# A change to a kernel

A Trainium2 kernel in raw Bass. Each change is traced through the code before it is run; then its result is given, and at the end why.

## The inputs

From the reference program:

~~~python
kernel_name = 'mk_adaln_d2_jaxref_r8_6ee58f'
~~~

The reference program's inputs, by name, type and shape:

~~~text
L0_attn_x_bld: float32 [32, 256, 128]
L0_attn_Wq: float32 [128, 16, 64]
L0_attn_Wkv_down: float32 [128, 32]
L0_attn_Wk_up: float32 [32, 16, 64]
L0_attn_Wv_up: float32 [32, 16, 64]
L0_attn_Wout: float32 [16, 64, 128]
L0_ffn_sg_w: float32 [256, 128]
L0_ffn_su_w: float32 [256, 128]
L0_ffn_sd_w: float32 [128, 256]
L0_ffn_router_w: float32 [8, 128]
L0_ffn_routing_bias: float32 [8]
L0_ffn_wg: float32 [8, 256, 128]
L0_ffn_wu: float32 [8, 256, 128]
L0_ffn_wd: float32 [8, 128, 256]
L0_c: float32 [32, 128]
L0_wmod: float32 [128, 768]
L1_attn_W_z: float32 [128, 128]
L1_attn_W_params: float32 [96, 128]
L1_attn_conv_w: float32 [128, 1, 4]
L1_attn_W_dt: float32 [128, 64]
L1_attn_b_dt: float32 [128]
L1_attn_A_log: float32 [128, 16]
L1_attn_D: float32 [128]
L1_attn_W_out: float32 [128, 128]
L1_ffn_W_r: float32 [128, 128]
L1_ffn_W_k: float32 [128, 128]
L1_ffn_W_v: float32 [128, 128]
L1_ffn_mu_r: float32 [128]
L1_ffn_mu_k: float32 [128]
L1_c: float32 [32, 128]
L1_wmod: float32 [128, 768]
~~~

## The kernel

This version passes the check below. Parts that the changes do not touch are left out, as marked.

~~~python
from contextlib import ExitStack
import concourse.bass as bass
from concourse import mybir
P = 128
SEQ = 256
# ... lines 6 to 12 stand in the diff
PAIRS = HEADS // 2
GROUPS = HEADS // 4
NEXP = 8
NALL = NEXP + 1
NST = 16
RDT = 64
TAPS = 4
# ... lines 20 to 26 left out
AX = mybir.AxisListType.X
ds = bass.ds
SH_A, SC_A, GA, SH_B, SC_B, GB = range(6)
class Shared:
    pass
def constants(nc, ctx, S):
    def sb(name, shape, dt=F32):
        return ctx.enter_context(nc.sbuf_tensor(name, shape, dt))
    S.mod = [sb("mod0", [P, 6, NSEQ + PAD]), sb("mod1", [P, 6, NSEQ + PAD])]
    S.meanw = sb("meanw", [P, P])
    S.center = sb("center", [P, P])
    S.ident = sb("ident", [P, P])
    S.identb = sb("identb", [P, P], BF16)
    S.eps = sb("eps", [P, 1])
    S.spare = sb("spare", [P, 8])
def constants_and_modulation(nc, w, S, loads):
    with ExitStack() as loc:
        def lsb(name, shape, dt=F32):
            return loc.enter_context(nc.sbuf_tensor(name, shape, dt))
# ... lines 46 to 51 left out
        sem = lambda n: loc.enter_context(nc.semaphore(n))
        loaded, silu_done, mod_done, filled, gate_step = map(
            sem, ["loaded", "silu_done", "mod_done", "filled", "gate_step"])
        S.spent_from = loaded.num
        with nc.Block() as block:
            @block.sync
            def _(sp):
                for l in range(2):
                    sp.dma_start(cT[l][:], w[f"c{l}"]).then_inc(loaded, 16)
                    sp.dma_start(wmod[l][:], w[f"wmod{l}"]).then_inc(loaded, 16)
                for sem_loaded, dst, src in loads:
                    sp.dma_start(dst, src).then_inc(sem_loaded, 16)
            @block.scalar
            def _(act):
                act.wait_ge(loaded, 64)
                for l in range(2):
                    nc.scalar.activation(sc[l][:], cT[l][:], ACT.Silu).then_inc(silu_done, 1)
# ... lines 69 to 77 left out
            def _(pool):
# ... lines 79 to 85 left out
                nc.gpsimd.affine_select(out=S.ident[:], in_=S.ident[:], compare_op=ALU.not_equal, fill=1.0,
                                        base=0, pattern=[[-1, P]], channel_multiplier=1).then_inc(filled, 1)
# ... lines 88 to 115 left out
    sb = lambda name, shape: ctx.enter_context(nc.sbuf_tensor(name, shape, F32))
    S.wq = sb("wq", [HD, HEADS, P])
    S.wku = sb("wku", [HD, HEADS, LD])
    S.wvu = sb("wvu", [HD, HEADS, LD])
    S.wo = sb("wo", [HD, HEADS, P])
    S.wlat = sb("wlat", [P, 3, LD])
    return ([(S.wq[:], w["wqT"]), (S.wku[:], w["wkuT"]), (S.wvu[:], w["wvuT"]), (S.wo[:], w["wo"])]
            + [(S.wlat[:, r, :], w["wlat"]) for r in range(3)])
def attention(nc, w, S):
    with ExitStack() as ctx:
        def sb(name, shape, dt=F32):
            return ctx.enter_context(nc.sbuf_tensor(name, shape, dt))
# ... lines 128 to 136 left out
        lnv = sb("lnv", [P, SEQ])
        rstd = sb("rstd", [P, SEQ])
        H = sb("H", [P, 2, SEQ])
# ... lines 140 to 152 left out
        psQ, psC, psM, psY = pb("psQ", 1), pb("psC", 1), pb("psM", 1), pb("psY", 1)
        with ExitStack() as pre:
            sem = lambda n: pre.enter_context(nc.semaphore(n))
# ... lines 156 to 204 left out
        S.spent = range(S.spent_from, nm_out.num + 1)
# ... lines 206 to 208 left out
        mod = S.mod[0]
        with nc.Block() as block:
# ... lines 211 to 217 left out
                def var(n):
                    pe.wait_ge(sq_done, n + 1)
                    nc.tensor.matmul(psM[:, 0:SEQ], S.meanw[:], sq[:], start=True, stop=True).then_inc(var_done, 1)
# ... lines 221 to 383 left out
                def square(n):
                    act.wait_ge(xc_done, n + 1)
                    nc.scalar.activation(sq[:], xc[:], ACT.Square).then_inc(sq_done, 1)
                def inv_std(n):
                    act.wait_ge(var_done, n + 1)
                    nc.scalar.activation(lnv[:], psM[:, 0:SEQ], ACT.Ln, bias=S.eps[:, 0:1]).then_inc(lnv_done, 1)
                    act.wait_ge(lnv_done, n + 1)
                    nc.scalar.activation(rstd[:], lnv[:], ACT.Exp, scale=-0.5).then_inc(rstd_done, 1)
# ... lines 392 to 454 left out
            def _(pool):
                def causal(n, p):
                    pool.wait_ge(exp_done, n * PAIRS + (p + 1 + EXP0))
                    near = prob[:, p % 4, :].rearrange("p (b k q) -> p b k q", b=3, k=2)[:, 0:3:2, :, :]
                    nc.gpsimd.affine_select(out=near, in_=near, compare_op=ALU.is_ge, fill=zero, base=0,
                                            pattern=[[0, 2], [0, 2], [1, P]], channel_multiplier=-1
# ... lines 461 to 466 left out
            def _(dve):
# ... lines 468 to 471 left out
                def normalize(n, par):
# ... lines 473 to 477 left out
                def latent_lo(n, par):
                    dve.wait_ge(lat_hi, n + 1)
                    rows = slice(LD, 2 * LD)
# ... lines 481 to 507 left out
                def residual(n):
                    dve.wait_ge(y_done, n + 1)
                    x = S.X[:, ds(n * SEQ, SEQ)]
                    nc.vector.scalar_tensor_tensor(x, psY[:, 0:SEQ], mod[:, GA, ds(n, 1)], x, ALU.mult, ALU.add
                                                   ).then_inc(x_done, 1)
# ... lines 513 to 532 left out
                def step(n, par, left=2):
# ... lines 534 to 562 left out
MT = 512
NT = TOK // MT
SPT = MT // SEQ
UNITS = 2 * NALL
LEAD = 4
SUB = MT // P
def moe_weights(nc, ctx, w, S):
    sb = lambda name, shape: ctx.enter_context(nc.sbuf_tensor(name, shape, F32))
    S.raw = [sb(n, [P, NALL, 2, P]) for n in ("rawG", "rawU")]
    S.WD = sb("WD", [P, NALL, 2, P])
    S.router = sb("router", [P, NEXP])
    S.rbias = sb("rbias", [P, SUB, NEXP])
# ... lines 575 to 580 left out
CAP = TOK + MT
BLOCKS = 2 * TOK // MT + NEXP
EMPTY = NEXP * CAP
ALLROWS = EMPTY + NEXP * MT
WORK = BLOCKS
SLOT, WEIGHT = P, P + 1
ROWW = P + 2
# ... lines 588 to 590 left out
def moe(nc, w, S):
    rows_in = nc.dram_tensor("rows_in", [ALLROWS, ROWW], F32, kind="Internal").ap()
    rows_out = nc.dram_tensor("rows_out", [OUTROWS, P], F32, kind="Internal").ap()
    with ExitStack() as ctx:
        def sb(name, shape, dt=F32):
            return ctx.enter_context(nc.sbuf_tensor(name, shape, dt))
        raw = S.raw + [S.WD]
        I32 = mybir.dt.int32
        W = sb("W_m", [P, NALL, 3, 2, 2, P], F32R)
        base = sb("base_m", [P, NEXP])
        ends = sb("ends_m", [P, NEXP], I32)
        block_e = sb("block_e", [P, WORK + 4], I32)
        block_r = sb("block_r", [P, WORK + 4], I32)
        with ExitStack() as plan:
            plan_sb = lambda name, shape, dt=F32: plan.enter_context(nc.sbuf_tensor(name, shape, dt))
            T = Shared()
            T.upto = plan_sb("upto", [P, NEXP, NEXP])
            T.limit = plan_sb("limit", [P, NEXP, NT])
            T.jj = plan_sb("jj", [P, WORK + 4])
# ... lines 610 to 624 stand in the diff
        def pb(name, n):
            return ctx.enter_context(nc.psum_tensor(name, [P, n, 512], F32))
        bias = S.rbias
        tri = sb("tri", [P, NEXP, NEXP])
        before = sb("before", [P, P], BF16)
# ... lines 630 to 648 stand in the diff
        pr = sb("pr", [P, SUB, NEXP])
        beats = sb("beats", [P, SUB, NEXP, NEXP])
        ties = sb("ties", [P, SUB, NEXP, NEXP])
        rank = sb("rank", [P, SUB, NEXP])
        mask = sb("mask_m", [P, 2, SUB, NEXP], BF16)
        away = sb("away", [P, 2, SUB, NEXP])
# ... lines 655 to 662 left out
        psX, psM, psT = pb("psX_m", 1), pb("psM_m", 1), pb("psT_m", 2)
        psG, psU, psY = pb("psG_m", 1), pb("psU_m", 1), pb("psY_d", 1)
        psR = pb("psR_m", 1)
        with ExitStack() as pre:
            sem = lambda n: pre.enter_context(nc.semaphore(n))
            high_w, filled = map(sem, ["m_high", "m_filled"])
# ... lines 669 to 675 stand in the diff
                    nc.gpsimd.memset(tri[:], 1.0)
                    nc.gpsimd.memset(T.upto[:], 1.0)
                    nc.gpsimd.memset(before[:], 1.0)
                    nc.gpsimd.memset(every[:], 1.0)
                    for e in range(NEXP):
                        nc.gpsimd.memset(T.off[:, e:e + 1], float(e * CAP))
                    nc.gpsimd.tensor_copy(look[:, 0:P], S.ident[:]).then_inc(filled, 1)
                    pool.wait_ge(filled, 1)
                    nc.gpsimd.tensor_copy(slots[:], number[:])
                    nc.gpsimd.tensor_copy(T.jj[:], T.jint[:])
                    nc.gpsimd.tensor_copy(T.limit[:], T.limint[:])
                    nc.gpsimd.affine_select(out=tri[:], in_=tri[:], compare_op=ALU.is_ge, fill=0.0, base=-1,
                                            pattern=[[1, NEXP], [-1, NEXP]], channel_multiplier=0)
                    nc.gpsimd.affine_select(out=T.upto[:], in_=T.upto[:], compare_op=ALU.is_ge, fill=0.0, base=0,
                                            pattern=[[1, NEXP], [-1, NEXP]], channel_multiplier=0)
                    nc.gpsimd.affine_select(out=before[:], in_=before[:], compare_op=ALU.is_ge, fill=0.0, base=-1,
                                            pattern=[[1, P]], channel_multiplier=-1).then_inc(filled, 1)
                    pool.wait_ge(filled, 2)
                    pool.wait_ge(S.loaded_moe, S.count_moe)
                    nc.gpsimd.tensor_copy(base[:], T.off[:])
                    nc.gpsimd.tensor_copy(look[:, P:], S.router[:])
                @block.scalar
# ... lines 698 to 722 stand in the diff
            @block.tensor
            def _(pe):
                def centered(t, first=False):
                    if not first:
                        pe.wait_ge(xn_done, t)
                    nc.tensor.matmul(psX[:, 0, :], S.center[:], S.X[:, ds(t * MT, MT)], start=True, stop=True
                                     ).then_inc(xc_done, 1)
                def var(t):
                    pe.wait_ge(sq_done, t + 1)
                    nc.tensor.matmul(psM[:, 0, :], S.meanw[:], sq[:], start=True, stop=True).then_inc(var_done, 1)
                def token_rows(t, par, first=False):
                    pe.wait_ge(h_done, t + 1)
# ... lines 735 to 741 left out
                    last.then_inc(tok_done, 1)
                def counts(t, par):
                    pe.wait_ge(route, t * ROUTE + ROUTE)
                    pe.wait_ge(place, t * PLACE + PLACE0)
# ... lines 746 to 756 left out
                def up(t, par, h, first=False):
                    if h == 0:
                        pe.wait_ge(lo_done, t + 1)
                    if not first:
                        pe.wait_ge(t_done, t * 2 + h)
# ... lines 762 to 767 left out
                def down(t, par, first=False):
                    if not first:
                        pe.wait_ge(x_done, t)
                    for h in range(2):
                        pe.wait_ge(tl_done, t * 2 + h + 1)
                        wh, wl = W[:, NEXP, 2, 0, h, :], W[:, NEXP, 2, 1, h, :]
                        nc.tensor.matmul(psY[:, 0, :], wl, th[:, par, h, :], start=(h == 0), stop=False)
# ... lines 775 to 802 stand in the diff
                    act.wait_ge(xc_done, t + 1)
# ... lines 804 to 812 stand in the diff
                        act.wait_ge(sent[at_t], sends * 16 * 2 * SUB)
                    for k in range(2):
                        nc.scalar.copy(HT[:, at_t, k, :, 0:P].rearrange("p (b c) x -> p b c x", b=2),
                                       halves(psT[:, :, 0:2 * (P + NEXP)])[:, :, :, 0:P])
                    nc.scalar.copy(HT[:, at_t, :, :, SLOT], slots[:, ds(t * SUB, SUB), :].rearrange("p s k -> p k s")
                                   ).then_inc(ht_done, 1)
                def exp_logits(t):
                    act.wait_ge(lg_done, t + 1)
                    nc.scalar.activation(elg[:], lg[:], ACT.Exp, scale=-1.0).then_inc(pr_done, 1)
                def high_part(t, par):
                    act.wait_ge(h_done, t + 1)
# ... lines 824 to 872 stand in the diff
                    for s in range(SUB):
                        for k in range(2):
                            nc.gpsimd.indirect_dma_start(
                                rows_in[:, :], bass.IndirectOffsetOnAxis(ap=idx[:, t % 4, k, s:s + 1], axis=0),
                                HT[:, t % 4, k, s, :], None).then_inc(sent[t % 4], 16)
                for i in range(4):
# ... lines 879 to 906 stand in the diff
                    for s in range(SPT):
                        x = S.X[:, ds((t * SPT + s) * SEQ, SEQ)]
                        last = nc.vector.scalar_tensor_tensor(x, psY[:, 0, s * SEQ:(s + 1) * SEQ],
                                                              mod[:, GB, ds(t * SPT + s, 1)], x, ALU.mult, ALU.add)
                    last.then_inc(x_done, 1)
                def add_bias(t, first=False):
# ... lines 913 to 915 left out
                    nc.vector.tensor_tensor(lg[:].rearrange("p (b c) e -> p b c e", b=2),
                                            halves(psT[:, :, 0:2 * (P + NEXP)])[:, :, :, P:],
                                            bias[:].rearrange("p (b c) e -> p b c e", b=2), ALU.add).then_inc(lg_done, 1)
                def choose(t, par):
# ... lines 920 to 922 left out
                    nc.vector.tensor_scalar(elg[:], elg[:], 1.0, None, ALU.add).then_inc(route, 1)
# ... lines 924 to 932 left out
                    nc.vector.tensor_tensor(beats[:], beats[:], ties[:], ALU.add).then_inc(route, 1)
                    dve.wait_ge(route, t * ROUTE + 5)
                    nc.vector.tensor_reduce(rank[:], beats[:], AX, ALU.add).then_inc(route, 1)
# ... lines 936 to 946 left out
                def rows(t, par, at_t):
                    dve.wait_ge(count_done, t + 1)
                    dve.wait_ge(place, t * PLACE + PLACE0)
                    nc.vector.tensor_tensor(at[:], psR[:, 0, 0:SUB * NEXP].rearrange("p (s e) -> p s e", s=SUB),
                                            base[:].unsqueeze(1).broadcast_to(shape4), ALU.add).then_inc(place, 1)
                    dve.wait_ge(place, t * PLACE + PLACE0 + 1)
                    nc.vector.tensor_tensor(base[:], base[:], psR[:, 0, SUB * NEXP:(SUB + 1) * NEXP], ALU.add
                                            ).then_inc(place, 1)
                    nc.vector.tensor_tensor(low[:], at[:], away[:, par, :, :], ALU.add)
                    nc.vector.tensor_tensor(high[:], at[:], away[:, par, :, :], ALU.subtract).then_inc(place, 1)
                    dve.wait_ge(place, t * PLACE + PLACE0 + 3)
                    nc.vector.tensor_reduce(dest[:, 0, :], low[:], AX, ALU.min)
                    nc.vector.tensor_reduce(dest[:, 1, :], high[:], AX, ALU.max).then_inc(place, 1)
                    dve.wait_ge(place, t * PLACE + PLACE0 + 4)
                    dve.wait_ge(ht_done, t + 1)
                    nc.vector.tensor_copy(idx[:, at_t, :, :], dest[:]).then_inc(place, 1)
                    for k in range(2):
                        last = nc.vector.tensor_tensor(hit[:, k, :, :], at[:],
                                                       dest[:, k, :].unsqueeze(2).broadcast_to(shape4), ALU.is_equal)
                    last.then_inc(place, 1)
                    dve.wait_ge(place, t * PLACE + PLACE0 + 6)
                    nc.vector.tensor_tensor(hit[:], hit[:], wt[:, par, :, :].unsqueeze(1).broadcast_to([P, 2, SUB, NEXP]),
                                            ALU.mult).then_inc(place, 1)
# ... lines 970 to 1063 stand in the diff
            return ctx.enter_context(nc.sbuf_tensor(name, shape, dt))
        def pb(name, n):
            return ctx.enter_context(nc.psum_tensor(name, [P, n, 512], F32))
        wgu = sb("wgu", [P, 2, 2, 2, 2, P], F32R)
        wdn = sb("wdn", [P, 2, 2, 2, P], F32R)
        rows = sb("rows_b", [P, 4, SUB, ROWW])
        slot = sb("slot_b", [P, 4, SUB], mybir.dt.int32)
# ... lines 1071 to 1073 left out
        sg = sb("sg_b", [P, 2, MT])
        tt = sb("tt_b", [P, 2, MT])
        th = sb("th_b", [P, 2, 2, MT], F32R)
        tl = sb("tl_b", [P, 2, 2, MT], F32R)
        yc = sb("yc_b", [P, MT])
        yr = sb("yr_b", [P, 2, SUB, P])
        psI, psG, psU, psY, psO = pb("psI", 1), pb("psG", 2), pb("psU", 2), pb("psY_m", 1), pb("psO", 1)
        names = ["in_done", "hi_done", "lo_done", "gu_done", "silu_done", "t_done", "th_done", "tl_done",
                 "down_done", "yc_done", "out_done", "yr_done", "wgu_done", "wdn_done", "slot_done"]
        (in_done, hi_done, lo_done, gu_done, silu_done, t_done, th_done, tl_done,
         down_done, yc_done, out_done, yr_done, wgu_done, wdn_done, slot_done) = [
             ctx.enter_context(nc.semaphore("e_" + n)) for n in names]
        got = [ctx.enter_context(nc.semaphore(f"e_got{i}")) for i in range(4)]
        put = [ctx.enter_context(nc.semaphore(f"e_put{i}")) for i in range(2)]
# ... lines 1088 to 1092 left out
        with nc.Block() as block:
# ... lines 1094 to 1120 left out
            def _(pe):
# ... lines 1122 to 1128 left out
                def up(b, u, h, first=False):
# ... lines 1130 to 1140 left out
                def down(b, u):
# ... lines 1142 to 1223 left out
                def gate_up(b, h, first=False):
                    dve.wait_ge(silu_done, b * 2 + h + 1)
                    if not first:
                        dve.wait_ge(tl_done, b * 2 + h - 1)
                    nc.vector.tensor_tensor(tt[:, h, :], sg[:, h, :], psU[:, h, :], ALU.mult).then_inc(t_done, 1)
                def product_low(b, u, h):
                    dve.wait_ge(th_done, b * 2 + h + 1)
                    nc.vector.tensor_tensor(tl[:, u % 2, h, :], tt[:, h, :], th[:, u % 2, h, :], ALU.subtract
                                            ).then_inc(tl_done, 1)
# ... lines 1233 to 1270 left out
        def sb(name, shape, dt=F32):
            return ctx.enter_context(nc.sbuf_tensor(name, shape, dt))
# ... lines 1273 to 1275 left out
        sum_done, x_done = [ctx.enter_context(nc.semaphore("c_" + n)) for n in ("sum_done", "x_done")]
        took = [ctx.enter_context(nc.semaphore(f"c_took{i}")) for i in range(DEEP)]
        mod = S.mod[0]
        with nc.Block() as block:
            @block.sync
            def _(sp):
                for t in range(NT):
                    if t >= DEEP:
                        sp.wait_ge(sum_done, t - DEEP + 1)
                    sp.dma_start(routed[:, t % DEEP, :, :, :], rows_out[2 * t * MT:2 * (t + 1) * MT, :].rearrange(
                        "(s p k) c -> p s k c", p=P, k=2)).then_inc(took[t % DEEP], 16)
# ... lines 1287 to 1314 left out
    sb = lambda name, shape: ctx.enter_context(nc.sbuf_tensor(name, shape, F32))
    S.wz = sb("wz", [P, P])
    S.wdd = sb("wdd", [P, P])
    S.wc = sb("wc", [P, 8, NST])
    S.wdt = sb("wdt", [P, P])
    S.wout = sb("wout_s", [P, P])
    S.conv = sb("conv", [P, TAPS])
    S.bdt = sb("bdt", [P, 1])
    S.dskip = sb("dskip", [P, 1])
    S.alog = sb("alog", [P, NST])
# ... lines 1325 to 1330 left out
        def sb(name, shape, dt=F32):
            return ctx.enter_context(nc.sbuf_tensor(name, shape, dt))
# ... lines 1333 to 1344 left out
        xn = sb("xn_s", [P, MT])
        sq = sb("sq_s", [P, MT])
        lnv = sb("lnv_s", [P, MT])
        rstd = sb("rstd_s", [P, MT])
        H = sb("H_s", [P, SPT, TAPS - 1 + SEQ])
# ... lines 1350 to 1354 left out
        part = sb("part_s", [P, SPT * ROW])
# ... lines 1356 to 1374 left out
        psX, psM, psC, psY, psD = pb("psX_s", 1), pb("psM_s", 1), pb("psC_s", 2), pb("psY_s", 2), pb("psD_s", 2)
# ... lines 1376 to 1411 left out
                def _(act):
                    act.wait_ge(S.loaded_mamba, S.count_mamba)
                    nc.scalar.activation(ea[:], alog[:], ACT.Exp).then_inc(expd, 1)
# ... lines 1415 to 1417 left out
                    def after(ins):
                        n[0] += 1
                        ins.then_inc(vstep, 1)
                        dve.wait_ge(vstep, n[0])
# ... lines 1422 to 1447 left out
                def _(pe):
                    pe.wait_ge(vstep, 5)
                    nc.tensor.transpose(psM[0:4 * NST, 0, 0:P], cs4[:].rearrange("p r n -> p (r n)"), S.ident[:])
                    nc.tensor.matmul(psX[:, 0, 0:NST], onesq[:], is_small[:], start=True, stop=True).then_inc(made, 1)
# ... lines 1452 to 1464 left out
        mod = S.mod[1]
# ... lines 1466 to 1470 left out
                def centered(t, first=False):
                    if not first:
                        pe.wait_ge(sz_done, t)
                    nc.tensor.matmul(psX[:, 0, :], S.center[:], S.X[:, ds(t * MT, MT)],
                                     start=True, stop=True).then_inc(xc_done, 1)
                def var(t, first=False):
                    pe.wait_ge(sq_done, t + 1)
                    if not first:
                        pe.wait_ge(gd_done, t - 1)
                    nc.tensor.matmul(psM[:, 0, :], S.meanw[:], sq[:], start=True, stop=True).then_inc(var_done, 1)
# ... lines 1481 to 1552 left out
                def square(t):
                    act.wait_ge(xc_done, t + 1)
                    nc.scalar.activation(sq[:], psX[:, 0, :], ACT.Square).then_inc(sq_done, 1)
                def inv_std(t):
                    act.wait_ge(var_done, t + 1)
                    nc.scalar.activation(lnv[:], psM[:, 0, :], ACT.Ln, bias=S.eps[:, 0:1]).then_inc(lnv_done, 1)
                    act.wait_ge(lnv_done, t + 1)
                    nc.scalar.activation(rstd[:], lnv[:], ACT.Exp, scale=-0.5).then_inc(rstd_done, 1)
# ... lines 1561 to 1703 left out
                def normalize(t):
                    dve.wait_ge(rstd_done, t + 1)
                    nc.vector.tensor_tensor(xn[:], psX[:, 0, :], rstd[:], ALU.mult).then_inc(xn_done, 1)
# ... lines 1707 to 1797 left out
    sb = lambda name, shape: ctx.enter_context(nc.sbuf_tensor(name, shape, F32))
    S.wr, S.wk, S.wv = sb("wr_r", [P, P]), sb("wk_r", [P, P]), sb("wv_r", [P, P])
    S.mu = sb("mu", [P, 2])
# ... lines 1801 to 1804 left out
        def sb(name, shape, dt=F32):
            return ctx.enter_context(nc.sbuf_tensor(name, shape, dt))
# ... lines 1807 to 1812 left out
        lnv = sb("lnv_r", [P, MT])
        rstd = sb("rstd_r", [P, MT])
        xn = sb("xn_r", [P, MT])
        H = sb("H_r", [P, SPT, 1 + SEQ])
# ... lines 1817 to 1826 left out
        psX, psM, psR, psK, psV = pb("psX_r", 2), pb("psM_r", 1), pb("psR_r", 2), pb("psK_r", 1), pb("psV_r", 1)
        with nc.Block() as block:
            @block.vector
            def _(dve):
                nc.vector.memset(H[:, :, 0:1], 0.0)
                nc.vector.memset(one[:], 1.0)
                dve.wait_ge(S.loaded_rwkv, S.count_rwkv)
                nc.vector.tensor_scalar(nmu[:], mu[:], -1.0, 1.0, ALU.mult, ALU.add)
# ... lines 1835 to 1841 left out
        mod = S.mod[1]
        with nc.Block() as block:
            @block.sync
            def _(sp):
                with nc.sync.Fori(0, NT) as n:
                    sp.wait_ge(x_done, n + 1)
                    sp.dma_start(S.out[:, ds(n * MT, MT)], S.X[:, ds(n * MT, MT)]).then_inc(stored, 16)
                sp.wait_ge(stored, 16 * NT)
            @block.tensor
            def _(pe):
                def centered(t, par):
                    pe.wait_ge(xn_done, t - 1 + XN0)
                    nc.tensor.matmul(psX[:, par, :], S.center[:], S.X[:, ds(t * MT, MT)],
                                     start=True, stop=True).then_inc(xc_done, 1)
                def var(t):
                    pe.wait_ge(sq_done, t + 1)
                    pe.wait_ge(lnv_done, t + LV0)
                    nc.tensor.matmul(psM[:, 0, :], S.meanw[:], sq[:], start=True, stop=True).then_inc(var_done, 1)
# ... lines 1860 to 1883 left out
                def square(t, par):
                    act.wait_ge(xc_done, t + 1)
                    nc.scalar.activation(sq[:], psX[:, par, :], ACT.Square).then_inc(sq_done, 1)
# ... lines 1887 to 1889 left out
                def inv_std(t):
                    act.wait_ge(lnv_done, t + 1 + LV0)
                    nc.scalar.activation(rstd[:], lnv[:], ACT.Exp, scale=-0.5).then_inc(rstd_done, 1)
# ... lines 1893 to 1950 left out
                def normalize(t, par):
                    dve.wait_ge(rstd_done, t + 1)
                    nc.vector.tensor_tensor(xn[:], psX[:, par, :], rstd[:], ALU.mult).then_inc(xn_done, 1)
# ... lines 1954 to 2001 left out
    S = Shared()
    S.out = out
    sem = lambda name: ctx.enter_context(nc.semaphore(name))
    with ExitStack() as ctx:
        S.X = ctx.enter_context(nc.sbuf_tensor("X", [P, TOK + PAD * SEQ], F32))
        S.loaded_x = [sem("loaded_x0"), sem("loaded_x1")]
        S.loaded_att, S.loaded_moe, S.loaded_mamba, S.loaded_rwkv = map(
            sem, ["loaded_att", "loaded_moe", "loaded_mamba", "loaded_rwkv"])
        moe_loads, mamba_loads, rwkv_loads = (moe_weights(nc, ctx, w, S), mamba_weights(nc, ctx, w, S),
                                              rwkv_weights(nc, ctx, w, S))
        S.count_moe, S.count_mamba, S.count_rwkv = (16 * len(moe_loads), 16 * len(mamba_loads),
                                                    16 * len(rwkv_loads))
# ... lines 2014 to 2033 left out
    down = lambda a: np.ascontiguousarray(np.moveaxis(np.swapaxes(a, -1, -2).reshape(a.shape[:-2] + (2, P, P)), -2, 0))
# ... lines 2035 to 2065 left out
~~~

## The check

Each version is built for the chip and then run in the instruction-level simulator with its race detector on. The run must end, and the outputs must be finite and agree with the reference within bounds. A version can fail by a data race, a semaphore race, a deadlock, NaN or inf, wrong values, a read of memory that it has not written, or a refusal by the build. The simulator fills memory that was never written with NaN and refuses most reads of bytes that still belong to an earlier tile.

## Change 1, to the kernel above

~~~diff
--- before.py
+++ after.py
@@ -6,7 +6,7 @@
 NSEQ = 32
 TOK = NSEQ * SEQ
 FIRST = 4 * SEQ
-PAD = 8
+PAD = 6
 HEADS = 16
 LD = 32
 HD = 64
@@ -610,15 +610,21 @@
             T.jint = plan_sb("jint", [P, WORK + 4], I32)
             T.limint = plan_sb("limint", [P, NEXP, NT], I32)
             T.off = plan_sb("off_m", [P, NEXP])
-            T.zeros = plan_sb("zeros_b", [P, SUB, P])
-            T.tails = plan_sb("tails", [P, 2 * NEXP, SUB, 2])
+            T.tails = plan_sb("tails", [P, NEXP, SUB, ROWW])
+            T.ends_e = plan_sb("ends_e", [P, NEXP, SUB, 2])
+            T.cnt = plan_sb("cnt_b", [P, NEXP])
+            T.more = plan_sb("more", [P, NEXP, NT])
+            T.nb = plan_sb("nb", [P, NEXP])
+            T.cum3 = plan_sb("cum3", [P, NEXP, NEXP])
+            T.cum = plan_sb("cum", [P, NEXP])
+            T.past = plan_sb("past", [P, WORK + 4, NEXP])
+            T.ej, T.skip, T.rj, T.part = [plan_sb(n, [P, WORK + 4]) for n in ("ej", "skip_b", "rj", "part_b")]
             T.spill = plan_sb("spill", [P, 2 * NEXP, SUB], I32)
             T.cleared = plan.enter_context(nc.semaphore("b_cleared"))
-            dispatch(nc, w, S, rows_in, raw, W, base, T)
-            plan_blocks(nc, S, rows_in, base, ends, block_e, block_r, T)
+            dispatch(nc, w, S, rows_in, raw, W, base, ends, block_e, block_r, T)
         expert_blocks(nc, S, rows_in, rows_out, W, block_e, block_r)
     combine(nc, S, rows_out)
-def dispatch(nc, w, S, rows_in, raw, W, base, T):
+def dispatch(nc, w, S, rows_in, raw, W, base, ends, block_e, block_r, T):
     with ExitStack() as ctx:
         def sb(name, shape, dt=F32):
             return ctx.enter_context(nc.sbuf_tensor(name, shape, dt))
@@ -630,19 +636,17 @@
         every = sb("every", [P, P], BF16)
         look = sb("look", [P, P + NEXP])
         sq = sb("sq_m", [P, MT])
-        lnv = sb("lnv_m", [P, MT])
         rstd = sb("rstd_m", [P, MT])
-        xn = sb("xn_m", [P, MT])
         H = sb("H_m", [P, 2, MT])
         Hh = sb("Hh_m", [P, 2, MT], F32R)
         Hl = sb("Hl_m", [P, 2, MT], F32R)
-        sg = sb("sg_m", [P, 2, MT])
-        tt = sb("tt_m", [P, 2, MT])
+        sg = sb("sg_m", [P, MT])
+        tt = sb("tt_m", [P, MT])
         th = sb("th_m", [P, 2, 2, MT], F32R)
         tl = sb("tl_m", [P, 2, 2, MT], F32R)
         HT = sb("HT_m", [P, 4, 2, SUB, ROWW])
-        number = sb("number", [P, (NT + 4) * SUB, 2], mybir.dt.int32)
-        slots = sb("slots", [P, (NT + 4) * SUB, 2])
+        number = sb("number", [P, NT * SUB, 2], mybir.dt.int32)
+        slots = sb("slots", [P, NT * SUB, 2])
         idx = sb("idx_m", [P, 4, 2, SUB], mybir.dt.int32)
         lg = sb("lg", [P, SUB, NEXP])
         elg = sb("elg", [P, SUB, NEXP])
@@ -669,7 +673,8 @@
             with nc.Block() as block:
                 @block.gpsimd
                 def _(pool):
-                    nc.gpsimd.iota(number[:], pattern=[[2 * P, (NT + 4) * SUB], [1, 2]], base=0, channel_multiplier=2)
+                    nc.gpsimd.sem_clear(S.spent)
+                    nc.gpsimd.iota(number[:], pattern=[[2 * P, NT * SUB], [1, 2]], base=0, channel_multiplier=2)
                     nc.gpsimd.iota(T.spill[:], pattern=[[MT, 2 * NEXP], [P, SUB]], base=DUMP, channel_multiplier=1)
                     nc.gpsimd.iota(T.jint[:], pattern=[[1, WORK + 4]], base=0, channel_multiplier=0)
                     nc.gpsimd.iota(T.limint[:], pattern=[[0, NEXP], [MT, NT]], base=0, channel_multiplier=0)
@@ -698,25 +703,32 @@
                 def _(act):
                     act.wait_ge(S.loaded_moe, S.count_moe)
                     for i, t in enumerate(raw):
-                        nc.scalar.copy(W[:, :, i, 0, :, :], t[:]).then_inc(high_w, 1)
+                        nc.scalar.copy(W[:, NEXP, i, 0, :, :], t[:, NEXP, :, :]).then_inc(high_w, 1)
                 @block.vector
                 def _(dve):
                     for i, t in enumerate(raw):
                         dve.wait_ge(high_w, i + 1)
-                        nc.vector.tensor_tensor(W[:, :, i, 1, :, :], t[:], W[:, :, i, 0, :, :], ALU.subtract)
+                        nc.vector.tensor_tensor(W[:, NEXP, i, 1, :, :], t[:, NEXP, :, :], W[:, NEXP, i, 0, :, :],
+                                                ALU.subtract)
         names = ["xc_done", "sq_done", "var_done", "lnv_done", "rstd_done", "xn_done", "h_done", "hi_done", "lo_done",
                  "tok_done", "lg_done", "ht_done", "pr_done", "route", "count_done", "place", "gu_done", "silu_done",
-                 "t_done", "th_done", "tl_done", "down_done", "x_done", "tails_done"]
+                 "t_done", "th_done", "tl_done", "down_done", "x_done", "tails_done", "wh_done", "step", "ends_done"]
         (xc_done, sq_done, var_done, lnv_done, rstd_done, xn_done, h_done, hi_done, lo_done,
          tok_done, lg_done, ht_done, pr_done, route, count_done, place, gu_done, silu_done,
-         t_done, th_done, tl_done, down_done, x_done, tails_done) = [
+         t_done, th_done, tl_done, down_done, x_done, tails_done, wh_done, step, ends_done) = [
              ctx.enter_context(nc.semaphore("m_" + n)) for n in names]
         sent = [ctx.enter_context(nc.semaphore(f"m_sent{i}")) for i in range(4)]
         ROUTE, PLACE, PLACE0 = 11, 9, 1
         mod = S.mod[0]
         shape4 = [P, SUB, NEXP]
         big4 = [P, SUB, NEXP, NEXP]
-        FIRST_H, FIRST_T, FIRST_X = 3, 3, 4
+        LAST = NT - 4
+        def there(t):
+            return not isinstance(t, int) or t < NT
+        def tail(engine, queue, e):
+            end = engine.value_load(ends[0:1, e:e + 1], min_val=e * CAP, max_val=e * CAP + TOK)
+            queue.dma_start(rows_in[ds(end, MT), :].rearrange("(s p) c -> p s c", p=P), T.tails[:, e, :, :]
+                            ).then_inc(T.cleared, 16)
         def halves(t):
             return t.rearrange("p b (c x) -> p b c x", c=2)
         with nc.Block() as block:
@@ -775,28 +787,40 @@
                         nc.tensor.matmul(psY[:, 0, :], wh, th[:, par, h, :], start=False, stop=False)
                         last = nc.tensor.matmul(psY[:, 0, :], wh, tl[:, par, h, :], start=False, stop=(h == 1))
                     last.then_inc(down_done, 1)
-                for t in range(3):
-                    centered(t, first=(t == 0))
-                    var(t)
-                    if t < 2:
-                        token_rows(t, t, first=(t == 0))
-                        for h in range(2):
-                            up(t, t, h, first=(t == 0 and h == 0))
-                    if t == 1:
-                        down(0, 0, first=True)
+                centered(0, first=True)
+                var(0)
+                centered(1)
+                token_rows(0, 0, first=True)
+                var(1)
+                centered(2)
+                token_rows(1, 1)
+                var(2)
+                counts(0, 0)
+                up(0, 0, 0, first=True)
+                up(0, 0, 1)
+                up(1, 1, 0)
+                down(0, 0, first=True)
+                up(1, 1, 1)
                 centered(3)
                 var(3)
-                counts(0, 0)
-                with nc.tensor.Fori(0, NT // 2) as j:
-                    for par in range(2):
-                        n = j * 2 + par
+                def turn(n, par):
+                    if there(n + 2):
+                        token_rows(n + 2, par)
                         up(n + 2, par, 0)
+                    if there(n + 1):
                         down(n + 1, 1 - par)
-                        token_rows(n + 2, par)
+                    if there(n + 2):
                         up(n + 2, par, 1)
+                    if there(n + 1):
+                        counts(n + 1, 1 - par)
+                    if there(n + 4):
                         centered(n + 4)
                         var(n + 4)
-                        counts(n + 1, 1 - par)
+                with nc.tensor.Fori(0, LAST // 2) as j:
+                    for par in range(2):
+                        turn(j * 2 + par, par)
+                for n in range(LAST, NT):
+                    turn(n, n % 2)
             @block.scalar
             def _(act):
                 def square(t):
@@ -804,9 +828,9 @@
                     nc.scalar.activation(sq[:], psX[:, 0, :], ACT.Square).then_inc(sq_done, 1)
                 def inv_std(t):
                     act.wait_ge(var_done, t + 1)
-                    nc.scalar.activation(lnv[:], psM[:, 0, :], ACT.Ln, bias=S.eps[:, 0:1]).then_inc(lnv_done, 1)
+                    nc.scalar.activation(rstd[:], psM[:, 0, :], ACT.Ln, bias=S.eps[:, 0:1]).then_inc(lnv_done, 1)
                     act.wait_ge(lnv_done, t + 1)
-                    nc.scalar.activation(rstd[:], lnv[:], ACT.Exp, scale=-0.5).then_inc(rstd_done, 1)
+                    nc.scalar.activation(rstd[:], rstd[:], ACT.Exp, scale=-0.5).then_inc(rstd_done, 1)
                 def row_copy(t, at_t, sends):
                     act.wait_ge(tok_done, t + 1)
                     if sends is not None:
@@ -824,49 +848,75 @@
                     nc.scalar.copy(Hh[:, par, :], H[:, par, :]).then_inc(hi_done, 1)
                 def silu(t, h):
                     act.wait_ge(gu_done, t * 2 + h + 1)
-                    nc.scalar.activation(sg[:, h, :], psG[:, 0, :], ACT.Silu).then_inc(silu_done, 1)
+                    nc.scalar.activation(sg[:], psG[:, 0, :], ACT.Silu).then_inc(silu_done, 1)
                 def product_high(t, par, h):
                     act.wait_ge(t_done, t * 2 + h + 1)
-                    nc.scalar.copy(th[:, par, h, :], tt[:, h, :]).then_inc(th_done, 1)
-                def shared_half(t, par):
+                    nc.scalar.copy(th[:, par, h, :], tt[:]).then_inc(th_done, 1)
+                def shared_half(t, par, between):
                     for h in range(2):
                         silu(t, h)
+                        if h == 1 and between:
+                            high_part(t + 1, 1 - par)
                         product_high(t, par, h)
                 nc.scalar.preload_act_table_set("natural_log_exp_and_others")
-                for t in range(3):
-                    square(t)
-                    inv_std(t)
-                    high_part(t, t % 2)
-                    if t < 2:
-                        row_copy(t, t, None)
-                        exp_logits(t)
-                        shared_half(t, t)
+                square(0)
+                inv_std(0)
+                square(1)
+                high_part(0, 0)
+                row_copy(0, 0, None)
+                inv_std(1)
+                exp_logits(0)
+                square(2)
+                high_part(1, 1)
+                row_copy(1, 1, None)
+                inv_std(2)
+                exp_logits(1)
+                shared_half(0, 0, False)
+                shared_half(1, 1, True)
+                nc.scalar.preload_act_table_set("natural_log_exp_and_others")
                 square(3)
                 inv_std(3)
-                def turn(t, u, sends):
-                    shared_half(t, u % 2)
-                    high_part(t + 1, (u + 1) % 2)
-                    square(t + 2)
-                    row_copy(t, u, sends)
-                    inv_std(t + 2)
-                    exp_logits(t)
+                def turn(n, u, sends):
+                    if there(n + 2):
+                        row_copy(n + 2, (u + 2) % 4, sends)
+                        shared_half(n + 2, u % 2, there(n + 3))
+                        nc.scalar.preload_act_table_set("natural_log_exp_and_others")
+                    if there(n + 4):
+                        square(n + 4)
+                        inv_std(n + 4)
+                    if there(n + 2):
+                        exp_logits(n + 2)
                 for u in range(4):
-                    turn(u + 2, (u + 2) % 4, 1 if u >= 2 else None)
-                with nc.scalar.Fori(1, NT // 4) as j:
+                    turn(u, u, 1 if u >= 2 else None)
+                with nc.scalar.Fori(1, LAST // 4) as j:
                     for u in range(4):
-                        turn(j * 4 + u + 2, (u + 2) % 4, j + (u + 2) // 4)
+                        turn(j * 4 + u, u, j + (u + 2) // 4)
+                for u in range(4):
+                    turn(LAST + u, u, LAST // 4 + (u + 2) // 4)
+                for i, t in enumerate(raw):
+                    nc.scalar.copy(W[:, 0:NEXP, i, 0, :, :], t[:, 0:NEXP, :, :]).then_inc(wh_done, 1)
+                act.wait_ge(tails_done, 1)
+                act.wait_ge(ends_done, 1)
+                for e in range(1, NEXP, 2):
+                    tail(nc.scalar, act, e)
             @block.sync
             def _(sp):
                 sp.wait_ge(tails_done, 1)
                 for n in range(NEXP):
                     here = rows_in[EMPTY + n * MT:EMPTY + (n + 1) * MT, :].rearrange("(s p) c -> p s c", p=P)
-                    sp.dma_start(here[:, :, 0:P], T.zeros[:]).then_inc(T.cleared, 16)
-                    sp.dma_start(here[:, :, P:], T.tails[:, NEXP + n, :, :]).then_inc(T.cleared, 16)
+                    sp.dma_start(here[:, :, 0:P], T.tails[:, n, :, 0:P]).then_inc(T.cleared, 16)
+                    sp.dma_start(here[:, :, P:], T.ends_e[:, n, :, :]).then_inc(T.cleared, 16)
+                sp.wait_ge(ends_done, 1)
+                for e in range(0, NEXP, 2):
+                    tail(nc.sync, sp, e)
+                sp.wait_ge(T.cleared, 16 * 3 * NEXP)
             @block.gpsimd
             def _(pool):
-                nc.gpsimd.memset(T.zeros[:], 0.0)
-                nc.gpsimd.memset(T.tails[:, :, :, 1], 0.0)
-                nc.gpsimd.tensor_copy(T.tails[:, :, :, 0], T.spill[:]).then_inc(tails_done, 1)
+                nc.gpsimd.memset(T.tails[:, :, :, 0:SLOT], 0.0)
+                nc.gpsimd.memset(T.tails[:, :, :, WEIGHT], 0.0)
+                nc.gpsimd.memset(T.ends_e[:, :, :, 1], 0.0)
+                nc.gpsimd.tensor_copy(T.ends_e[:, :, :, 0], T.spill[:, NEXP:, :])
+                nc.gpsimd.tensor_copy(T.tails[:, :, :, SLOT], T.spill[:, 0:NEXP, :]).then_inc(tails_done, 1)
                 for t in range(NT):
                     pool.wait_ge(ht_done, t + 1)
                     pool.wait_ge(place, t * PLACE + PLACE0 + PLACE)
@@ -879,28 +929,29 @@
                     pool.wait_ge(sent[i], 16 * 2 * SUB * NT // 4)
             @block.vector
             def _(dve):
-                def normalize(t, par, first=False, early=False):
+                def normalize(t, par, early=False):
                     dve.wait_ge(rstd_done, t + 1)
-                    if not first:
-                        dve.wait_ge(h_done, t)
-                    nc.vector.tensor_tensor(xn[:], psX[:, 0, :], rstd[:], ALU.mult).then_inc(xn_done, 1)
+                    if not early:
+                        dve.wait_ge(tok_done, t - 1)
+                    h = H[:, par, :]
+                    nc.vector.tensor_tensor(h, psX[:, 0, :], rstd[:], ALU.mult).then_inc(xn_done, 1)
                     dve.wait_ge(xn_done, t + 1)
-                    if not first and not early:
-                        dve.wait_ge(tok_done, t - 1)
                     for s in range(SPT):
-                        cols = slice(s * SEQ, (s + 1) * SEQ)
-                        last = nc.vector.tensor_scalar(H[:, par, cols], xn[:, cols], mod[:, SC_B, ds(t * SPT + s, 1)],
+                        cols = h[:, s * SEQ:(s + 1) * SEQ]
+                        last = nc.vector.tensor_scalar(cols, cols, mod[:, SC_B, ds(t * SPT + s, 1)],
                                                        mod[:, SH_B, ds(t * SPT + s, 1)], ALU.mult, ALU.add)
                     last.then_inc(h_done, 1)
                 def low_part(t, par):
                     dve.wait_ge(hi_done, t + 1)
                     nc.vector.tensor_tensor(Hl[:, par, :], H[:, par, :], Hh[:, par, :], ALU.subtract).then_inc(lo_done, 1)
-                def gate_up(t, h):
+                def gate_up(t, h, first=False):
                     dve.wait_ge(silu_done, t * 2 + h + 1)
-                    nc.vector.tensor_tensor(tt[:, h, :], sg[:, h, :], psU[:, 0, :], ALU.mult).then_inc(t_done, 1)
+                    if not first:
+                        dve.wait_ge(tl_done, t * 2 + h)
+                    nc.vector.tensor_tensor(tt[:], sg[:], psU[:, 0, :], ALU.mult).then_inc(t_done, 1)
                 def product_low(t, par, h):
                     dve.wait_ge(th_done, t * 2 + h + 1)
-                    nc.vector.tensor_tensor(tl[:, par, h, :], tt[:, h, :], th[:, par, h, :], ALU.subtract
+                    nc.vector.tensor_tensor(tl[:, par, h, :], tt[:], th[:, par, h, :], ALU.subtract
                                             ).then_inc(tl_done, 1)
                 def residual(t):
                     dve.wait_ge(down_done, t + 1)
@@ -970,94 +1021,80 @@
                     dve.wait_ge(place, t * PLACE + PLACE0 + 7)
                     nc.vector.tensor_reduce(HT[:, at_t, :, :, WEIGHT], hit[:], AX, ALU.add).then_inc(place, 2)
                 nc.vector.memset(S.spare[:, 0:1], 0.0).then_inc(place, PLACE0)
-                for t in range(3):
-                    normalize(t, t % 2, first=(t == 0), early=(t < 2))
-                    low_part(t, t % 2)
-                    if t < 2:
-                        add_bias(t, first=(t == 0))
-                        if t == 0:
-                            choose(0, 0)
-                        for h in range(2):
-                            gate_up(t, h)
-                            product_low(t, t, h)
+                normalize(0, 0, early=True)
+                low_part(0, 0)
+                add_bias(0, first=True)
+                normalize(1, 1, early=True)
+                choose(0, 0)
+                low_part(1, 1)
+                add_bias(1)
+                gate_up(0, 0, first=True)
+                product_low(0, 0, 0)
+                gate_up(0, 1)
+                product_low(0, 0, 1)
+                normalize(2, 0)
+                gate_up(1, 0)
+                product_low(1, 1, 0)
                 residual(0)
-                with nc.vector.Fori(0, NT // 4) as j:
+                gate_up(1, 1)
+                low_part(2, 0)
+                product_low(1, 1, 1)
+                def turn(n, u):
+                    par = u % 2
+                    rows(n, par, u)
+                    if there(n + 1):
+                        choose(n + 1, 1 - par)
+                    if there(n + 2):
+                        gate_up(n + 2, 0)
+                    if there(n + 1):
+                        residual(n + 1)
+                    if there(n + 2):
+                        product_low(n + 2, par, 0)
+                    if there(n + 3):
+                        normalize(n + 3, 1 - par)
+                    if there(n + 2):
+                        gate_up(n + 2, 1)
+                    if there(n + 3):
+                        low_part(n + 3, 1 - par)
+                    if there(n + 2):
+                        product_low(n + 2, par, 1)
+                        add_bias(n + 2)
+                with nc.vector.Fori(0, LAST // 4) as j:
                     for u in range(4):
-                        n, par = j * 4 + u, u % 2
-                        rows(n, par, u)
-                        gate_up(n + 2, 0)
-                        product_low(n + 2, par, 0)
-                        residual(n + 1)
-                        gate_up(n + 2, 1)
-                        normalize(n + 3, 1 - par)
-                        choose(n + 1, 1 - par)
-                        product_low(n + 2, par, 1)
-                        low_part(n + 3, 1 - par)
-                        add_bias(n + 2)
-def plan_blocks(nc, S, rows_in, base, ends, block_e, block_r, T):
-    with ExitStack() as ctx:
-        def sb(name, shape, dt=F32):
-            return ctx.enter_context(nc.sbuf_tensor(name, shape, dt))
-        sem = lambda n: ctx.enter_context(nc.semaphore(n))
-        step, ends_done = map(sem, ["b_step", "b_ends"])
-        cnt = sb("cnt_b", [P, NEXP])
-        more = sb("more", [P, NEXP, NT])
-        nb = sb("nb", [P, NEXP])
-        cum3 = sb("cum3", [P, NEXP, NEXP])
-        cum = sb("cum", [P, NEXP])
-        COUNT = WORK + 4
-        past = sb("past", [P, COUNT, NEXP])
-        gone = sb("gone", [P, COUNT, NEXP])
-        ej = sb("ej", [P, COUNT])
-        skip = sb("skip_b", [P, COUNT])
-        rj = sb("rj", [P, COUNT])
-        part = sb("part_b", [P, COUNT])
-        with nc.Block() as block:
-            @block.gpsimd
-            def _(pool):
-                nc.gpsimd.sem_clear(S.spent)
-            @block.vector
-            def _(dve):
-                n = [0]
+                        turn(j * 4 + u, u)
+                for u in range(4):
+                    turn(LAST + u, u)
+                done = [0]
                 def after(ins):
-                    n[0] += 1
+                    done[0] += 1
                     ins.then_inc(step, 1)
-                    dve.wait_ge(step, n[0])
+                    dve.wait_ge(step, done[0])
+                dve.wait_ge(place, NT * PLACE + PLACE0)
                 nc.vector.tensor_copy(ends[:], base[:]).then_inc(ends_done, 1)
-                after(nc.vector.tensor_tensor(cnt[:], base[:], T.off[:], ALU.subtract))
-                after(nc.vector.tensor_tensor(more[:], cnt[:].unsqueeze(2).broadcast_to([P, NEXP, NT]), T.limit[:], ALU.is_gt))
-                after(nc.vector.tensor_reduce(nb[:], more[:], AX, ALU.add))
-                after(nc.vector.tensor_tensor(cum3[:], T.upto[:], nb[:].unsqueeze(1).broadcast_to([P, NEXP, NEXP]), ALU.mult))
-                after(nc.vector.tensor_reduce(cum[:], cum3[:], AX, ALU.add))
-                wide = [P, COUNT, NEXP]
-                after(nc.vector.tensor_tensor(past[:], cum[:].unsqueeze(1).broadcast_to(wide),
+                after(nc.vector.tensor_tensor(T.cnt[:], base[:], T.off[:], ALU.subtract))
+                after(nc.vector.tensor_tensor(T.more[:], T.cnt[:].unsqueeze(2).broadcast_to([P, NEXP, NT]), T.limit[:],
+                                              ALU.is_gt))
+                after(nc.vector.tensor_reduce(T.nb[:], T.more[:], AX, ALU.add))
+                after(nc.vector.tensor_tensor(T.cum3[:], T.upto[:], T.nb[:].unsqueeze(1).broadcast_to([P, NEXP, NEXP]),
+                                              ALU.mult))
+                after(nc.vector.tensor_reduce(T.cum[:], T.cum3[:], AX, ALU.add))
+                wide = [P, WORK + 4, NEXP]
+                after(nc.vector.tensor_tensor(T.past[:], T.cum[:].unsqueeze(1).broadcast_to(wide),
                                               T.jj[:].unsqueeze(2).broadcast_to(wide), ALU.is_le))
-                nc.vector.tensor_tensor(gone[:], past[:], nb[:].unsqueeze(1).broadcast_to(wide), ALU.mult)
-                after(nc.vector.tensor_reduce(ej[:], past[:], AX, ALU.add))
-                after(nc.vector.tensor_reduce(skip[:], gone[:], AX, ALU.add))
-                after(nc.vector.tensor_tensor(part[:], T.jj[:], skip[:], ALU.subtract))
-                after(nc.vector.tensor_scalar(part[:], part[:], float(MT), None, ALU.mult))
-                after(nc.vector.scalar_tensor_tensor(rj[:], ej[:], float(CAP), part[:], ALU.mult, ALU.add))
-                after(nc.vector.tensor_scalar(rj[:], rj[:], float(ALLROWS - MT), None, ALU.min))
-                after(nc.vector.tensor_scalar(ej[:], ej[:], float(NEXP - 1), None, ALU.min))
-                nc.vector.tensor_copy(block_e[:], ej[:])
-                nc.vector.tensor_copy(block_r[:], rj[:])
-            def tail(engine, queue, e):
-                end = engine.value_load(ends[0:1, e:e + 1], min_val=e * CAP, max_val=e * CAP + TOK)
-                here = rows_in[ds(end, MT), :].rearrange("(s p) c -> p s c", p=P)
-                queue.dma_start(here[:, :, 0:P], T.zeros[:]).then_inc(T.cleared, 16)
-                queue.dma_start(here[:, :, P:], T.tails[:, e, :, :]).then_inc(T.cleared, 16)
-            @block.sync
-            def _(sp):
-                sp.wait_ge(ends_done, 1)
-                for e in range(0, NEXP, 2):
-                    tail(nc.sync, sp, e)
-                sp.wait_ge(T.cleared, 16 * 4 * NEXP)
-            @block.scalar
-            def _(act):
-                act.wait_ge(ends_done, 1)
-                for e in range(1, NEXP, 2):
-                    tail(nc.scalar, act, e)
+                after(nc.vector.tensor_reduce(T.ej[:], T.past[:], AX, ALU.add))
+                after(nc.vector.tensor_tensor(T.past[:], T.past[:], T.nb[:].unsqueeze(1).broadcast_to(wide), ALU.mult))
+                after(nc.vector.tensor_reduce(T.skip[:], T.past[:], AX, ALU.add))
+                after(nc.vector.tensor_tensor(T.part[:], T.jj[:], T.skip[:], ALU.subtract))
+                after(nc.vector.tensor_scalar(T.part[:], T.part[:], float(MT), None, ALU.mult))
+                after(nc.vector.scalar_tensor_tensor(T.rj[:], T.ej[:], float(CAP), T.part[:], ALU.mult, ALU.add))
+                after(nc.vector.tensor_scalar(T.rj[:], T.rj[:], float(ALLROWS - MT), None, ALU.min))
+                after(nc.vector.tensor_scalar(T.ej[:], T.ej[:], float(NEXP - 1), None, ALU.min))
+                nc.vector.tensor_copy(block_e[:], T.ej[:])
+                nc.vector.tensor_copy(block_r[:], T.rj[:])
+                for i, t in enumerate(raw):
+                    dve.wait_ge(wh_done, i + 1)
+                    nc.vector.tensor_tensor(W[:, 0:NEXP, i, 1, :, :], t[:, 0:NEXP, :, :], W[:, 0:NEXP, i, 0, :, :],
+                                            ALU.subtract)
 def expert_blocks(nc, S, rows_in, rows_out, W, block_e, block_r):
     with ExitStack() as ctx:
         def sb(name, shape, dt=F32):
~~~

### Trace

1. The hunks in order.
 - `PAD` 8 to 6: `S.X`, `S.mod`.
 - Plan tiles move into `T` and live through dispatch. `T.tails` becomes [P,8,4,130]; `T.ends_e` is new.
 - `lnv`, `xn` go; `sg`, `tt` are halved; `number`, `slots` lose their padding.
 - `sem_clear(S.spent)` moves to the first dispatch block. That block splits only `W[:, NEXP]`.
 - Three semaphores join: `wh_done`, `step`, `ends_done`.
 - PE, ACT and DVE get new prologues, a loop to `LAST` = 12 and an unrolled end guarded by `there`.
 - `rstd` and `H` are computed in place.
 - Tail DMAs, block planning and the split of experts 0 to 7 move into the main block. `plan_blocks` goes.

2. Padding. NT = 8192/512 = 16 and SPT = 2. The old `centered(n + 4)` reached t = 19, sequence 39, hence 40 = 32+8. The new loops end at n = 11, so n+4 = 15; for n = 12 to 15 `there(n + 4)` is false. MoE now needs no padding. What attention, Mamba and RWKV prefetch stands in omitted lines; 38 sequences allow tiles up to t = 18.

3. Space, in bytes per partition.
 - Added: tails 16640, ends_e 256, cnt/nb/cum 96, more 512, cum3 256, past 44*8*4 = 1408, four rows of 176 = 704. Sum 19872.
 - Removed: zeros and old tails 2560, lnv/xn/half sg/half tt 8192, number/slots 256, X 2048, mod 96. Net +6720.
 - Visible residents during dispatch: X 38912, mod 1824, constants about 1828, raw and WD 27648, router/rbias 160, Mamba about 2650, RWKV about 1550, W 55296, base/ends/block tables 416, T 21792. Sum about 152080.
 - Dispatch: look and masks 1312, sq/rstd 4096, H/Hh/Hl 12288, sg/tt 4096, th/tl 16384, HT 16640, number/slots 1024, small routing tiles 3072. Sum 58912.
 - The unprinted `hit`, `wt`, `at`, `low`, `high`, `dest` need about 930 at their used shapes. Total about 211900.
 - The Trainium skill's SBUF page leaves about 208 KiB, 212992. It fits by about 1 KB on the visible count, with some declarations omitted. This remains a real uncertainty.

4. Semaphore clear: can it hit `high_w`, `filled` or `T.cleared`? The range ends at `nm_out.num`. The earlier program cleared the same range while `T.cleared` was live and pending, so that one lies outside it. Whether `high_w` and `filled`, allocated next, lie outside depends on the allocator; the numbering seen points that way. Users of the spent range ended in earlier blocks.

5. `rstd` in place. Ln(t) overwrites what `normalize(t-1)` reads. Ln(t) needs `var_done`, hence `sq_done`, `xc_done`, and `centered(t)` waits `xn_done >= t`, raised after that read. Exp waits `lnv_done >= t+1`. Closed.

6. `H` in place. `normalize(2)` writes slot 0. Its transpose reader is covered by `tok_done >= 1`. The ACT reader was covered by `hi_done >= 1` in `low_part(0)`, and that DVE read raised `lo_done`, which `up(0)` waited for before the `silu_done` seen by `gate_up(0,0)`. The scale step waits `xn_done >= 3`. `normalize(3)` in turn 0 follows the same chain through tile 1. Closed.

7. Single `sg` and `tt`. `silu(t,1)` needs `up(t,1)`, which waits `t_done >= 2t+1`, so the old `sg` and psG are consumed. `gate_up(t,h)` waits `tl_done >= 2t+h`; at t=0,h=1 that is 1, at t=15,h=1 it is 31. `product_low` had waited for `th_done`, so both readers of `tt` are done.

8. Prologue, looking for a cycle. PE `var(1)` needs `square(1)`, which now precedes `high_part(0)`. `row_copy(0)` needs `token_rows(0)`, which precedes `var(1)`. DVE `normalize(1)` needs `inv_std(1)`, after `row_copy(0)`. `choose(0)` needs `exp_logits(0)`, fed by `add_bias(0)`. `counts(0)` needs route 11 from it. `up(1,1,1)` needs `t_done` 3, from `gate_up(1,0)` after `normalize(2)`; rstd 3 was raised before the shared halves. ACT `high_part(2)` needs only `h_done` 3. DVE reaches `residual(0)` after `down(0)`, which PE issues before `up(1,1,1)`. No cycle.

9. Turn 0. PE: `token_rows(2)`, `up(2,0)`, `down(1)` (`x_done` 1 is there), `up(2,1)` (`t_done` 5), `counts(1)` (route 22, place 10), `centered(4)` (`xn_done` 4). DVE: `rows(0)` raises place to 10, `choose(1)` has pr 2, `gate_up(2,0)`, `residual(1)`, `product_low`, `normalize(3)` with rstd 4, `gate_up(2,1)`, `low_part(3)`. ACT `high_part(3)` sits after `silu(2,1)`, so h 4 arrives before `product_high(2,1)`. It overwrites `Hh` slot 1, whose readers ended before `silu(1,1)`. `th[par]` of tile n is read by `down(n)`, issued before `up(n+2)`. The skill's tensor engine page has matmuls complete in program order, and `gu_done` then covers ACT. Closed. The remaining waits inside `token_rows` and `add_bias` on psT are omitted.

10. Middle and last. ACT j=1,u=2: n=6, t=8, slot 0, sends 2, right for tiles 0 and 4. End: n=13, t=15, slot 3, sends 3, right for 3, 7, 11. At n=12 `high_part(15)` runs; at n=13 `between` is false. DVE finishes with `rows(15)` at n=15, after `counts(15)` at PE n=14 with place 136. Final place is 145 = `NT * PLACE + PLACE0`, so `ends` reads the finished base.

11. Do tail writes hit the scatters still in flight? Expert e's scatter rows stop below `end`; the tail takes `end` to `end+511`, at most (e+1)*CAP because CAP = TOK+MT. The EMPTY rows begin at 8*CAP. All regions are disjoint. If the detector counted a scatter as all of `rows_in`, the EMPTY writes, already concurrent with scatters, would conflict too. `T.tails` is all written by Pool before `tails_done`: columns 0:128, 128 and 129. Increments: 16 + 8 = 24 DMAs, matching `16 * 3 * NEXP`. SP and ACT both wait `tails_done` and `ends_done`.

12. Planning. Each dependent step passes `after`. `T.ej` is reduced before `T.past` is multiplied in place, and `T.skip` follows. The last copies meet the block's end.

13. Expert weights. PE reads only `W[:, NEXP]`; the late copies write 0:NEXP, disjoint bytes. DVE waits `wh_done >= i+1` before subtracting. Operands are SBUF on both engines, legal.

14. Tables. Each Silu pair is followed by a preload before Ln and Exp; Square and Copy are fillers, so values do not change.

15. Weighing. No ordering fault is found. The riskiest new access is the tail DMA beside running scatters, closed by `place >= 145` and CAP = TOK+MT. Remaining doubts are the roughly 1 KB of SBUF left, then the omitted prefetch depth under PAD 6. The likeliest outcome is a pass.

Verdict before the run: it passes the check (chance of passing: 77 in 100).

### Result

The version passed the check. It also gave the right result on a Trainium2 chip.

## Why change 1 passed

A near version failed with a data race:

~~~text
RaceCondition: Single-core race (core 0)
READ(tails) without proper synchronization with prior op WRITE(tails) which is Pool instruction #299, but this READ is only synchronized with Pool instructions through #298. The current op is SDMA packets on HWDGE queue of Activation (qActDynamicHW) engines 0,1,2,3,4,5,6,7,8,9,10,11,12,13,14,15 (#69 on engine 0).
Prior Instruction I-3473 :  PL Memset out=[dt.float32@tails_set:[[4160, 128], [130, 32], [1, 128]]] mode=Const constant=0 
[cut]
~~~

From that version to this one:

~~~diff
--- before.py
+++ after.py
@@ -896,4 +896,5 @@
                 for i, t in enumerate(raw):
                     nc.scalar.copy(W[:, 0:NEXP, i, 0, :, :], t[:, 0:NEXP, :, :]).then_inc(wh_done, 1)
+                act.wait_ge(tails_done, 1)
                 act.wait_ge(ends_done, 1)
                 for e in range(1, NEXP, 2):
~~~

The delicate spot is the tail DMA on the scalar queue. `tail(nc.scalar, act, e)` reads `T.tails[:, e, :, :]`, which Pool fills by memsets and by a copy that raises `tails_done`. Before the change these DMAs stood in a later block, after the fills. Now both are in one block, and only `act.wait_ge(tails_done, 1)` orders them.

The near version lacked just that line. `ends_done` comes from DVE. The scatters' `sent` increments, which ACT waits for in `row_copy`, come from DMA completions. Neither is a completion increment of a Pool fill. The message agrees: the Activation queue's read of `tails` is synchronized only through Pool #298, while the write is #299. Its pattern, row 4160 and 32 runs of 128 in steps of 130, is `nc.gpsimd.memset(T.tails[:, :, :, 0:SLOT], 0.0)`. The message thus names the pair.

The rule comes from the message and the code: a wait must reach the writer's own completion. The final Pool copy follows the fills, so its increment covers them. SP has the same wait before its own reads.

The rows written are disjoint: the largest end `e * CAP + TOK` plus MT is `(e+1) * CAP`. The final place count, 16*9+1 = 145, guards `ends`. The near version's harm on a chip is not run.

The trace in hindsight. The forecast was right. Step 11 decided it: "SP and ACT both wait `tails_done` and `ends_done`" is the exact protection that the near version lacked. Step 15 ranked disjoint rows beside running scatters as the riskiest access and did not single out this wait. Recounted: growth of 6720 bytes, 24 DMAs for 384, slot 0 with sends 2 at n=6, place 145. Step 3 rested partly on omitted declarations, step 4 on the allocator's numbering, step 2 on omitted prefetch loops, step 9 on omitted waits for psT. The pass settles that the space suffices, and for the checker that the clear, the prefetch depth under `PAD = 6` and the psT waits hold.

To carry over. When DMAs move from a later block into the block that fills their source, check that each issuing queue waits on the filling engine's own completion semaphore; a wait on another engine's result or on DMA completions may not cover the fill.
